# A change to a kernel

A Trainium2 kernel in Tile for eight cores. Each change is traced through the code before it is run; then its result is given, and at the end why.

## The inputs

From the reference program:

~~~python
kernel_name = 'mk_sandwich_d1_jaxref_r4_2db92d'
_drawn_inputs = setup_float32
def setup_float32(seed: int=0):
    np.random.seed(seed)
    _w = jnp.asarray
    def _L0_attn_setup():
        import jax, jax.numpy as jnp
        import numpy as np
        DIM = 256
        EPS = 1e-05
        def _layernorm(x, w, b):
            mu = jnp.mean(x, axis=-1, keepdims=True)
            var = jnp.mean(jnp.square(x - mu), axis=-1, keepdims=True)
            return (x - mu) * jax.lax.rsqrt(var + EPS) * w + b
        key = jax.random.key(0)
        ks = jax.random.split(key, 7)
        C = DIM
        x = jax.random.normal(ks[0], (4, 1024, C), dtype=jnp.float32)
        norm_w = jnp.ones((C,), dtype=jnp.float32)
        norm_b = jnp.zeros((C,), dtype=jnp.float32)
        s = 1.0 / np.sqrt(C)
        qkv_w = jax.random.uniform(ks[1], (3 * C, C), dtype=jnp.float32, minval=-s, maxval=s)
        qkv_b = jax.random.uniform(ks[2], (3 * C,), dtype=jnp.float32, minval=-s, maxval=s)
        proj_w = jax.random.uniform(ks[3], (C, C), dtype=jnp.float32, minval=-s, maxval=s)
        proj_b = jax.random.uniform(ks[4], (C,), dtype=jnp.float32, minval=-s, maxval=s)
        return {'x': x, 'norm_w': norm_w, 'norm_b': norm_b, 'qkv_w': qkv_w, 'qkv_b': qkv_b, 'proj_w': proj_w, 'proj_b': proj_b}
    _L0_attn_in = _L0_attn_setup()
    def _L0_ffn_setup():
        import jax, jax.numpy as jnp
        import numpy as np
        B, M, D = (4, 512, 256)
        N, P = (64, 32)
        key = jax.random.key(0)
        k1, k2, k3, k4 = jax.random.split(key, 4)
        x = jax.random.normal(k1, (B, M, D), dtype=jnp.float32)
        phi = jax.random.normal(k2, (D, N, P), dtype=jnp.float32) * (1.0 / np.sqrt(D))
        W = jax.random.normal(k3, (N, D, D), dtype=jnp.float32) * (1.0 / np.sqrt(D))
        b = jax.random.normal(k4, (N, D), dtype=jnp.float32) * 0.01
        return {'x': x, 'phi': phi, 'W': W, 'b': b}
    _L0_ffn_in = _L0_ffn_setup()
    _d = {'L0_attn_x': _L0_attn_in['x'], 'L0_attn_norm_w': _L0_attn_in['norm_w'], 'L0_attn_norm_b': _L0_attn_in['norm_b'], 'L0_attn_qkv_w': _L0_attn_in['qkv_w'], 'L0_attn_qkv_b': _L0_attn_in['qkv_b'], 'L0_attn_proj_w': _L0_attn_in['proj_w'], 'L0_attn_proj_b': _L0_attn_in['proj_b'], 'L0_ffn_phi': _L0_ffn_in['phi'], 'L0_ffn_W': _L0_ffn_in['W'], 'L0_ffn_b': _L0_ffn_in['b']}
    _x0 = _d['L0_attn_x']
    _d['L0_attn_x'] = jax.random.normal(jax.random.fold_in(jax.random.key(0), 1), (2, 2048, 256), dtype=_x0.dtype)
    del _x0
    return _d
def setup_float32(seed=0):
    import zlib
    import numpy as np
    out = dict(_drawn_inputs(seed))
    spreads = {'L0_attn_norm_w': (1.0, 0.2), 'L0_attn_norm_b': (0.0, 0.1)}
    factors = {'L0_attn_proj_b': 8.0, 'L0_ffn_b': 8.0}
    for name, (base, spread) in spreads.items():
        noise = np.random.default_rng([zlib.crc32(name.encode()), seed]).standard_normal(out[name].shape)
        drawn = base * np.exp(spread * noise) if base else spread * noise
        out[name] = jnp.asarray(drawn.astype(out[name].dtype))
    for name, factor in factors.items():
        out[name] = (out[name] * factor).astype(out[name].dtype)
    return out
def setup_inputs():
    return {k: jnp.asarray(v).astype(jnp.bfloat16) for k, v in setup_float32(0).items()}
~~~

## The kernel

This version passes the check below.

~~~python
from contextlib import ExitStack
from concourse import bass, mybir
from concourse.replica_groups import get_cc_xor_peer_info
GROUPS = [list(range(8))]
EPS = 1e-5
LIMIT = (24.0 / 16.0) ** 2
def input_shard_spec():
    cores = ("core_a", "core_b", "hbm")
    return {
        "L0_attn_x": (None, cores, None),
        "L0_ffn_W": (cores, None, None),
        "L0_ffn_b": (cores, None),
    }
def kernel(tc, ins, outs):
    nc = tc.nc
    bf = mybir.dt.bfloat16
    f32 = mybir.dt.float32
    A = mybir.ActivationFunctionType
    O = mybir.AluOpType
    E = mybir.EngineType
    x_d = ins["L0_attn_x"]
    out = outs[0]
    V, S_, G, P = nc.vector, nc.scalar, nc.gpsimd, nc.tensor
    with ExitStack() as es:
        cp = es.enter_context(tc.sbuf_pool(name="cp", bufs=1))
        wp = es.enter_context(tc.sbuf_pool(name="wp", bufs=2))
        pa = es.enter_context(tc.tile_pool(name="pa", bufs=2, space=bass.MemoryType.PSUM))
        pb = es.enter_context(tc.tile_pool(name="pb", bufs=3, space=bass.MemoryType.PSUM))
        py = es.enter_context(tc.tile_pool(name="py", bufs=1, space=bass.MemoryType.PSUM))
        def T(name, shape, dt=bf):
            return cp.tile(shape, dt, name=name)
        es.enter_context(tc.manual_schedule(engines={E.PE, E.DVE, E.Activation, E.SP, E.Pool}))
        x = T("x", [128, 4, 256])
        nc.sync.dma_start(out=x[:, 0:2, :], in_=x_d[0].rearrange("(j p) f -> p j f", p=128))
        nc.scalar.dma_start(out=x[:, 2:4, :], in_=x_d[1].rearrange("(j p) f -> p j f", p=128))
        qkv = T("qkv", [128, 6, 256])
        qkv_d = ins["L0_attn_qkv_w"].rearrange("(t p) c -> p t c", p=128)
        w_bc = T("w_bc", [128, 256])
        b_bc = T("b_bc", [128, 256])
        nc.sync.dma_start(out=b_bc[:], in_=ins["L0_attn_norm_b"][:].unsqueeze(0).to_broadcast([128, 256]))
        nc.sync.dma_start(out=qkv[:, 0:4, :], in_=qkv_d[:, 0:4, :])
        nc.sync.dma_start(out=w_bc[:], in_=ins["L0_attn_norm_w"][:].unsqueeze(0).to_broadcast([128, 256]))
        nc.sync.dma_start(out=qkv[:, 4:6, :], in_=qkv_d[:, 4:6, :])
        pw = T("pw", [128, 2, 256])
        nc.sync.dma_start(out=pw[:], in_=ins["L0_attn_proj_w"].rearrange("(t p) c -> p t c", p=128))
        qbias = T("qbias", [128, 6])
        nc.sync.dma_start(out=qbias[:], in_=ins["L0_attn_qkv_b"].rearrange("(t p) -> p t", p=128))
        pbz = T("pbz", [128, 256])
        G.memset(pbz[:], 0.0)
        nc.sync.dma_start(out=pbz[127:128, :], in_=ins["L0_attn_proj_b"][:].unsqueeze(0))
        phi = [T(f"phi{k}", [128, 2048]) for k in range(2)]
        phi_d = ins["L0_ffn_phi"].rearrange("(k p) n q -> p k (n q)", p=128)
        W = [T(f"W{k}", [128, 4, 2, 256]) for k in range(2)]
        W_d = ins["L0_ffn_W"].rearrange("n (k p) e -> p n k e", p=128)
        yb = T("yb", [128, 2, 256])
        zero = T("zero", [128, 512])
        V.memset(zero[:], 0.0)
        epst = T("epst", [128, 1], f32)
        V.memset(epst[:], EPS)
        warm = T("warm", [128, 1], f32)
        S_.activation(warm[:], epst[:], A.Sqrt)
        ident = T("ident", [128, 128])
        nident = T("nident", [128, 128])
        for tile_, val in ((ident, 1.0), (nident, -1.0)):
            G.memset(tile_[:], 0.0)
            G.affine_select(out=tile_[:], in_=tile_[:], pattern=[[-1, 128]], base=0,
                            channel_multiplier=1, compare_op=O.not_equal, fill=val)
        fin = [T(f"fin{t}", [128, 8, 256]) for t in range(4)]
        V.memset(fin[0][:, 1:8, :], 0.0)
        V.memset(fin[1][:, 1:8, :], 0.0)
        G.memset(fin[2][:, 1:8, :], 0.0)
        S_.copy(out=fin[3][:, 1:8, :], in_=zero[:, 0:256].unsqueeze(1).to_broadcast([128, 7, 256]))
        ones = T("ones", [128, 1])
        V.memset(ones[:], 1.0)
        mhalf = T("mhalf", [128, 2], f32)
        V.memset(mhalf[:], -0.5)
        gs = [T(f"gs{b}", [128, 8, 64]) for b in range(2)]
        gr = [T(f"gr{b}", [128, 8, 64]) for b in range(2)]
        tsb = T("tsb", [64, 256])
        tall = T("tall", [128, 4, 256])
        sls = [T(f"sls{g}", [128, 8, 256]) for g in range(4)]
        slr = [T(f"slr{g}", [128, 8, 256]) for g in range(4)]
        ysb = [T(f"ysb{q}", [128, 2, 256]) for q in range(2)]
        ey = [T(f"ey{q}", [128, 8, 2, 258]) for q in range(2)]
        for q in range(2):
            G.memset(ey[q][:, :, :, 256:258], 1.0)
        so = [g[:] for g in gr] + [tall[:]] + [s[:] for s in slr] + [e[:] for e in ey] + [f[:] for f in fin]
        cc = es.enter_context(tc.collective(replica_groups=GROUPS, shared_outs=so, sems=13))
        sems = cc.sems
        def dummy(n):
            wps = py.tile([128, 512], f32, name="wps", tag="y")
            for i in range(n):
                P.matmul(wps[:], lhsT=zero[:, 0:128], rhs=zero[:], start=i == 0, stop=i == n - 1)
        st = T("st", [128, 4, 6], f32)
        mv = T("mv", [128, 4, 2], f32)
        vv = T("vv", [128, 4], f32)
        rsq = T("rsq", [128, 4], f32)
        xm = [T(f"xm{t}", [128, 256]) for t in range(4)]
        ru = [T(f"ru{t}", [128, 256]) for t in range(4)]
        dummy(9)
        gp = []
        for h in range(2):
            p = slice(2 * h, 2 * h + 2)
            tt = (2 * h, 2 * h + 1)
            for t in tt:
                V.bn_stats(out=st[:, t, :], in_=x[:, t, :])
            for t in tt:
                V.bn_aggr(out=mv[:, t, :], in_=st[:, t, :])
            V.tensor_scalar(out=vv[:, p], in0=mv[:, p, 1], scalar1=1.0 + EPS, scalar2=EPS * EPS, op0=O.mult, op1=O.add)
            V.reciprocal(out=rsq[:, p], in_=vv[:, p])
            for t in tt[::-1]:
                S_.activation(xm[t][:, 255:256], vv[:, t:t + 1], A.Sqrt)
            for t in tt:
                V.tensor_scalar(out=xm[t][:, 0:255], in0=x[:, t, 0:255], scalar1=mv[:, t, 0:1], scalar2=None, op0=O.subtract)
            V.tensor_scalar(out=ru[tt[1]][:], in0=xm[tt[1]][:], scalar1=rsq[:, tt[1]:tt[1] + 1], scalar2=None, op0=O.mult)
            S_.activation(ru[tt[0]][:], xm[tt[0]][:], A.Identity, scale=rsq[:, tt[0]:tt[0] + 1])
            g_ = pa.tile([128, 2, 256], f32, name="gp", tag="a")
            gp.append(g_)
            for kc in range(2):
                for j in range(2):
                    P.matmul(g_[:, kc, :], lhsT=xm[tt[j]][:, kc * 128:kc * 128 + 128], rhs=ru[tt[j]][:],
                             start=j == 0, stop=j == 1)
        def gs_evac(b):
            o_ = gs[b][:].rearrange("p s (k j) -> p k s j", k=4)
            i_ = gp[b][:].rearrange("p k (c s j) -> p (k c) s j", c=2, s=8)
            if b == 0:
                S_.copy(out=o_, in_=i_)
            else:
                V.tensor_copy(out=o_, in_=i_)
            inc = cc.remote_dma_broadcast_einops(gr[b][:], gs[b][:], remote_sem=sems[b], rearrange="R p S f -> S p R f")
            cc.wait_inc(sems[b], inc, acquire=[gr[b][:]])
        junk = T("junk", [128, 6, 256])
        cb = T("cb", [128, 6], f32)
        s255 = T("s255", [128, 6], f32)
        qw = T("qw", [128, 6, 256])
        wt = T("wt", [128, 6, 256])
        for o in range(6):
            G.tensor_tensor(out=junk[:, o, :], in0=qkv[:, o, :], in1=b_bc[:], op=O.mult)
        def cbsum(o):
            S_.activation(junk[:, o, :], junk[:, o, :], A.Identity, accum_out=cb[:, o:o + 1])
        def fold_w(a, b):
            V.tensor_tensor(out=qw[:, a:b, :], in0=qkv[:, a:b, :], in1=w_bc[:].unsqueeze(1).to_broadcast([128, b - a, 256]), op=O.mult)
        def fold_s(a, b):
            V.tensor_copy(out=s255[:, a:b], in_=qw[:, a:b, 255])
        def fold_x(a, b):
            for o in range(a, b):
                V.tensor_scalar(out=wt[:, o, 0:255], in0=qw[:, o, 0:255], scalar1=s255[:, o:o + 1], scalar2=None, op0=O.subtract)
        def col255(a, b):
            V.tensor_tensor(out=wt[:, a:b, 255], in0=cb[:, a:b], in1=qbias[:, a:b], op=O.add)
        ve = T("ve", [128, 4], f32)
        rho = T("rho", [128, 4], f32)
        evv = T("evv", [128, 4], f32)
        diag = [T(f"diag{t}", [128, 128]) for t in range(4)]
        fold_w(0, 4)
        V.tensor_scalar(out=ve[:], in0=mv[:, :, 1], scalar1=EPS, scalar2=None, op0=O.add)
        gs_evac(0)
        gs_evac(1)
        fold_s(0, 4)
        V.reciprocal(out=ve[:], in_=ve[:])
        V.tensor_scalar(out=evv[:], in0=vv[:], scalar1=EPS, scalar2=None, op0=O.mult)
        fold_x(0, 4)
        V.tensor_tensor(out=ve[:], in0=ve[:], in1=vv[:], op=O.mult)
        for o in range(4):
            cbsum(o)
        S_.activation(rho[:], ve[:], A.Sqrt)
        cbsum(4)
        cbsum(5)
        nc.sync.dma_start(out=phi[0][:], in_=phi_d[:, 0, :])
        V.tensor_copy(out=phi[1][0:1, 0:1], in_=gs[1][0:1, 0, 0:1])
        nc.sync.dma_start(out=phi[1][:], in_=phi_d[:, 1, :])
        pwT = T("pwT", [128, 2, 256])
        ptp = pb.tile([128, 2, 256], bf, name="ptp", tag="b")
        for oc in range(2):
            for ec in range(2):
                P.transpose(ptp[:, oc, ec * 128:ec * 128 + 128], pw[:, ec, oc * 128:oc * 128 + 128], ident[:])
        utp = pb.tile([128, 2, 512], bf, name="utp", tag="b")
        xmT = T("xmT", [128, 2, 512])
        for kc in range(2):
            for t in range(4):
                P.transpose(utp[:, kc, t * 128:t * 128 + 128], xm[t][:, kc * 128:kc * 128 + 128], ident[:])
        dummy(4)
        fold_w(4, 6)
        fold_s(4, 6)
        col255(0, 4)
        fold_x(4, 6)
        ap_ = pb.tile([128, 2, 256], f32, name="ap", tag="b")
        Am = T("Am", [128, 2, 256])
        Qm = T("Qm", [128, 2, 256])
        S_.copy(out=pwT[:], in_=ptp[:])
        for ic in range(2):
            for oc in range(2):
                P.matmul(ap_[:, ic, :], lhsT=wt[:, oc, ic * 128:ic * 128 + 128], rhs=wt[:, 2 + oc, :],
                         start=oc == 0, stop=oc == 1)
        S_.mul(out=Am[:], in_=ap_[:], mul=1.0 / 16.0)
        gsum = T("gsum", [128, 2, 2, 32])
        g4 = [T(f"g4{b}", [128, 4, 64]) for b in range(2)]
        for b in range(2):
            V.tensor_tensor(out=g4[b][:], in0=gr[b][:, 0:4, :], in1=gr[b][:, 4:8, :], op=O.add)
        col255(4, 6)
        for b in range(2):
            V.tensor_tensor(out=g4[b][:, 0:2, :], in0=g4[b][:, 0:2, :], in1=g4[b][:, 2:4, :], op=O.add)
        for b in range(2):
            V.tensor_tensor(out=gsum[:, :, b, :], in0=g4[b][:, 0, :].rearrange("p (k j) -> p k j", k=2),
                            in1=g4[b][:, 1, :].rearrange("p (k j) -> p k j", k=2), op=O.add)
        V.tensor_copy(out=xmT[:], in_=utp[:])
        qp = pb.tile([128, 2, 256], f32, name="qp", tag="b")
        for ic in range(2):
            for oc in range(2):
                P.matmul(qp[:, ic, :], lhsT=wt[:, 4 + oc, ic * 128:ic * 128 + 128], rhs=pwT[:, oc, :],
                         start=oc == 0, stop=oc == 1)
        S_.copy(out=Qm[:], in_=qp[:])
        rps = [pa.tile([128, 512], f32, name=f"rp{j}", tag="a") for j in range(2)]
        Rm = [T(f"Rm{j}", [128, 512]) for j in range(2)]
        def rmm(jc):
            for ic in range(2):
                P.matmul(rps[jc][:], lhsT=Am[:, ic, jc * 128:jc * 128 + 128], rhs=xmT[:, ic, :], start=ic == 0, stop=ic == 1)
        tp = pb.tile([64, 256], f32, name="tp", tag="b")
        for kc in range(2):
            P.matmul(tp[:], lhsT=gsum[:, kc].rearrange("p b j -> p (b j)"), rhs=Qm[:, kc, :], start=kc == 0, stop=kc == 1)
        rmm(0)
        rmm(1)
        for t in range(4):
            G.tensor_tensor(out=diag[t][:], in0=ident[:], in1=rho[:, t:t + 1].to_broadcast([128, 128]), op=O.mult)
        V.tensor_copy(out=tsb[:], in_=tp[:])
        inc = 0
        for i in range(4):
            inc += cc.remote_dma_broadcast_einops(tall[:, i, :], tsb[16 * i:16 * i + 16, :], remote_sem=sems[2],
                                                  repeat="R p e -> S (R p) e")
        cc.wait_inc(sems[2], inc, acquire=[tall[:]])
        S_.copy(out=Rm[0][:], in_=rps[0][:])
        V.tensor_copy(out=Rm[1][:], in_=rps[1][:])
        for k in range(2):
            V.tensor_copy(out=W[k][0:1, 0, 0, 0:1], in_=tsb[0:1, 0:1])
            nc.sync.dma_start(out=W[k][:], in_=W_d[:, 4 * k:4 * k + 4])
        for i in range(4):
            nc.sync.dma_start(out=yb[32 * i:32 * i + 32, :, :],
                              in_=ins["L0_ffn_b"][i::4, :].unsqueeze(0).to_broadcast([32, 2, 256]))
        S_.activation(warm[:], epst[:], A.Exp)
        sqp = [T(f"sqp{k}", [128, 2048]) for k in range(2)]
        S_.activation(sqp[0][:], phi[0][:], A.Square)
        S_.activation(sqp[1][:, 1024:2048], phi[1][:, 1024:2048], A.Square)
        for h in range(2):
            c = slice(512 * h, 512 * h + 512)
            G.tensor_tensor(out=sqp[1][:, c], in0=phi[1][:, c], in1=phi[1][:, c], op=O.mult)
        x1 = [T(f"x1{t}", [128, 256]) for t in range(4)]
        z = [T(f"z{t}", [128, 256]) for t in range(4)]
        st2 = [T(f"st2{t}", [128, 6], f32) for t in range(4)]
        mv2 = [T(f"mv2{j}", [128, 2, 2], f32) for j in range(2)]
        v2 = [T(f"v2{j}", [128, 2], f32) for j in range(2)]
        r2 = [T(f"r2{j}", [128, 2], f32) for j in range(2)]
        v3 = [T(f"v3{t}", [128, 1], f32) for t in range(4)]
        r3 = [T(f"r3{t}", [128, 1], f32) for t in range(4)]
        mr2 = [T(f"mr2{j}", [128, 2], f32) for j in range(2)]
        m3 = [T(f"m3{j}", [128, 2], f32) for j in range(2)]
        sq3 = [T(f"sq3{t}", [128, 1], f32) for t in range(4)]
        junk3 = [T(f"junk3{b}", [128, 256]) for b in range(2)]
        zT = T("zT", [128, 2, 512])
        zd = [T(f"zd{j}", [128, 2, 128]) for j in range(2)]
        ops = {}
        for j in range(2):
            op_ = pa.tile([128, 2, 512], f32, name="op", tag="a")
            for b in range(2):
                t = 2 * b + j
                tok = slice(t * 128, t * 128 + 128)
                o_ = op_[:, b, 0:256]
                ops[t] = o_
                P.matmul(o_, lhsT=diag[t][:], rhs=x[:, t, :], start=True, stop=False)
                P.matmul(o_, lhsT=xmT[:, 1, tok], rhs=pbz[:], start=False, stop=False)
        for j in range(2):
            for b in range(2):
                t = 2 * b + j
                tok = slice(t * 128, t * 128 + 128)
                for kc in range(2):
                    P.matmul(ops[t], lhsT=Rm[kc][:, tok], rhs=tall[:, 2 * b + kc, :], start=False, stop=kc == 1)
        def pair(ap, j):
            return ap.rearrange("p (b j) -> p j b", j=2)[:, j]
        for j in range(2):
            for b in range(2):
                V.bn_stats(out=st2[2 * b + j][:], in_=ops[2 * b + j])
            for b in range(2):
                V.bn_aggr(out=mv2[j][:, b, :], in_=st2[2 * b + j][:])
            V.tensor_tensor(out=v2[j][:], in0=mv2[j][:, :, 1], in1=pair(evv[:], j), op=O.add)
            G.tensor_tensor(out=r2[j][:], in0=v2[j][:], in1=mhalf[:], op=O.pow)
        def x1_mm(j, b):
            t = 2 * b + j
            V.scalar_tensor_tensor(out=x1[t][:], in0=ops[t], scalar=r2[j][:, b:b + 1], in1=x[:, t, :], op0=O.mult, op1=O.add)
        def sq(j, b):
            t = 2 * b + j
            S_.activation(junk3[b][:], x1[t][:], A.Square, scale=-1.0, bias=m3[j][:, b:b + 1], accum_out=sq3[t][:])
        def ln3_var(j, b):
            t = 2 * b + j
            V.tensor_scalar(out=v3[t][:], in0=sq3[t][:], scalar1=1.0 / 256.0, scalar2=EPS, op0=O.mult, op1=O.add)
            G.tensor_tensor(out=r3[t][:], in0=v3[t][:], in1=mhalf[:, 0:1], op=O.pow)
        def z_mm(j, b):
            t = 2 * b + j
            V.tensor_scalar(out=z[t][:], in0=x1[t][:], scalar1=m3[j][:, b:b + 1], scalar2=r3[t][:], op0=O.subtract, op1=O.mult)
        def zdiff(j):
            zdp = pb.tile([128, 2, 128], f32, name="zdp", tag="b")
            for kc in range(2):
                c = slice(kc * 128, kc * 128 + 128)
                P.matmul(zdp[:, kc, :], lhsT=z[j][:, c], rhs=ident[:], start=True, stop=False)
                P.matmul(zdp[:, kc, :], lhsT=z[2 + j][:, c], rhs=nident[:], start=False, stop=True)
            return zdp
        for j in range(2):
            V.tensor_tensor(out=mr2[j][:], in0=mv2[j][:, :, 0], in1=r2[j][:], op=O.mult)
            x1_mm(j, 0)
            V.tensor_tensor(out=m3[j][:], in0=mr2[j][:], in1=pair(mv[:, :, 0], j), op=O.add)
            sq(j, 0)
            if j == 1:
                ln3_var(0, 0)
            x1_mm(j, 1)
            sq(j, 1)
        dummy(12)
        nrm = pb.tile([128, 16], f32, name="nrm", tag="b")
        for blk in range(16):
            for k in range(2):
                P.matmul(nrm[:, blk:blk + 1], lhsT=sqp[k][:, blk * 128:blk * 128 + 128], rhs=ones[:], start=k == 0, stop=k == 1)
        dummy(3)
        ln3_var(0, 1)
        z_mm(0, 0)
        ln3_var(1, 0)
        z_mm(0, 1)
        ln3_var(1, 1)
        zdp0 = zdiff(0)
        V.tensor_copy(out=zd[0][:], in_=zdp0[:])
        z_mm(1, 0)
        z_mm(1, 1)
        phv = [p_[:].rearrange("p (s g f) -> p g s f", s=8, g=4) for p_ in phi]
        ths = {}
        dps = {}
        sp = pb.tile([128, 4], f32, name="sp", tag="b")
        S = T("S", [128, 4], f32)
        def colsum():
            for b in range(2):
                for dc in range(2):
                    for j in range(2):
                        P.matmul(sp[:, 2 * b + dc:2 * b + dc + 1], lhsT=z[2 * b + j][:, dc * 128:dc * 128 + 128], rhs=ones[:],
                                 start=j == 0, stop=j == 1)
            V.tensor_scalar(out=S[:], in0=sp[:], scalar1=0.5, scalar2=None, op0=O.mult)
        def dmm(g, j):
            if j == 0:
                dps[g] = pa.tile([128, 2, 512], f32, name="dp", tag="a")
            dp = dps[g]
            for kc in range(2):
                P.matmul(dp[:, j, :], lhsT=zd[j][:, kc, :], rhs=phv[kc][:, g], start=kc == 0, stop=kc == 1)
            if j == 1:
                th = wp.tile([128, 2, 512], bf, name="th")
                S_.activation(th[:], dp[:], A.Tanh, scale=0.5)
                ths[g] = th
        def smm(g, b, dc):
            i = 2 * b + dc
            slp = pb.tile([128, 512], f32, name="slp", tag="b")
            for j in range(2):
                P.matmul(slp[:], lhsT=z[2 * b + j][:, dc * 128:dc * 128 + 128], rhs=ths[g][:, j, :], start=j == 0, stop=j == 1)
            dst = sls[g][:, :, i * 64:i * 64 + 64]
            src = slp[:].rearrange("p (s f) -> p s f", s=8)
            sg = 0.5 if b == 0 else -0.5
            if dc == 0:
                V.tensor_scalar(out=dst, in0=src, scalar1=sg, scalar2=S[:, i:i + 1], op0=O.mult, op1=O.add)
            else:
                S_.activation(dst, src, A.Identity, scale=sg, bias=S[:, i:i + 1])
        def ssend(g):
            inc = cc.remote_dma_broadcast_einops(slr[g][:], sls[g][:], remote_sem=sems[3 + g], rearrange="R p S f -> S p R f")
            cc.wait_inc(sems[3 + g], inc, acquire=[slr[g][:]])
        s4 = [T(f"s4{g}", [128, 4, 256]) for g in range(4)]
        ss = [T(f"ss{g}", [128, 256]) for g in range(4)]
        def slsum(g, k):
            if k == 0:
                V.tensor_tensor(out=s4[g][:], in0=slr[g][:, 0:4, :], in1=slr[g][:, 4:8, :], op=O.add)
            elif k == 1:
                V.tensor_tensor(out=s4[g][:, 0:2, :], in0=s4[g][:, 0:2, :], in1=s4[g][:, 2:4, :], op=O.add)
            else:
                V.tensor_tensor(out=ss[g][:], in0=s4[g][:, 0, :], in1=s4[g][:, 1, :], op=O.add)
        def ymm(q):
            yp = py.tile([128, 2, 256], f32, name="yp", tag="y")
            for b in range(2):
                for dc in range(2):
                    for i in range(4):
                        g = 2 * q + i // 2
                        h = i % 2
                        c0 = (2 * b + dc) * 64 + h * 32
                        n = 2 * g + h
                        P.matmul(yp[32 * i:32 * i + 32, b, :], lhsT=ss[g][:, c0:c0 + 32], rhs=W[n // 4][:, n % 4, dc, :],
                                 start=dc == 0, stop=dc == 1, tile_position=(0, 32 * i))
            V.tensor_tensor(out=ysb[q][:], in0=yp[:], in1=yb[:, q, :].unsqueeze(1).to_broadcast([128, 2, 256]), op=O.add)
            inc = cc.remote_dma_broadcast_einops(ey[q][:, :, :, 0:256], ysb[q][:], remote_sem=sems[7 + q], repeat="R p b e -> S p R b e")
            cc.wait_inc(sems[7 + q], inc, acquire=[ey[q][:]])
        PT = [T(f"PT{k}", [128, 2, 512]) for k in range(8)]
        def lT(k):
            lp = pa.tile([128, 2, 512], f32, name="lp", tag="a")
            for h in range(2):
                blk = 2 * k + h
                for kc in range(2):
                    P.matmul(lp[:, h, :], lhsT=phi[kc][:, blk * 128:blk * 128 + 128], rhs=zT[:, kc, :], start=kc == 0, stop=kc == 1)
            S_.activation(PT[k][:], lp[:], A.Exp)
        dmm(0, 0)
        zdp1 = zdiff(1)
        dmm(1, 0)
        V.tensor_copy(out=zd[1][:], in_=zdp1[:])
        dmm(0, 1)
        dmm(1, 1)
        colsum()
        nmax = T("nmax", [128, 1])
        V.tensor_reduce(out=nmax[:], in_=nrm[:], op=O.max, axis=mybir.AxisListType.X)
        ztp = pb.tile([128, 2, 512], bf, name="ztp", tag="b")
        for t in range(4):
            for kc in range(2):
                P.transpose(ztp[:, kc, t * 128:t * 128 + 128], z[t][:, kc * 128:kc * 128 + 128], ident[:])
        V.tensor_copy(out=zT[:], in_=ztp[:])
        order = ((0, 0), (0, 1), (1, 0), (1, 1))
        for g in range(2):
            for bd in order:
                smm(g, *bd)
            ssend(g)
            if g == 0:
                nrow = py.tile([1, 128], f32, name="nrow", tag="y")
                P.matmul(nrow[:], lhsT=nmax[:], rhs=ident[:], start=True, stop=True)
                ntop = T("ntop", [1, 1], f32)
                flag = T("flag", [1, 1], mybir.dt.int32)
                V.tensor_reduce(out=ntop[:], in_=nrow[:], op=O.max, axis=mybir.AxisListType.X)
                V.tensor_scalar(out=flag[:], in0=ntop[:], scalar1=LIMIT, scalar2=None, op0=O.is_gt)
            dmm(g + 2, 0)
            dmm(g + 2, 1)
        slsum(0, 0)
        smm(2, 0, 0)
        slsum(0, 1)
        smm(2, 0, 1)
        smm(2, 1, 0)
        slsum(0, 2)
        smm(2, 1, 1)
        ssend(2)
        for bd in order:
            smm(3, *bd)
        ssend(3)
        for k in range(3):
            slsum(1, k)
        lT(0)
        lT(1)
        ymm(0)
        lT(2)
        lT(3)
        for k in range(3):
            slsum(2, k)
        for k in range(3):
            slsum(3, k)
        lT(4)
        lT(5)
        ymm(1)
        lT(6)
        lT(7)
        unsafe = nc.values_load(flag[0:1, 0:1], engines=[E.PE, E.DVE, E.Activation], min_val=0, max_val=1)
        with tc.If(unsafe > 0):
            for t in range(4):
                lt = [pa.tile([128, 2, 512], f32, name="lt", tag="a") for _ in range(2)]
                mx = wp.tile([128, 2], f32, name="mx")
                nmx = wp.tile([128, 1], f32, name="nmx")
                et = wp.tile([128, 2048], bf, name="et")
                for h in range(2):
                    for i in range(2):
                        c = (2 * h + i) * 512
                        for kc in range(2):
                            P.matmul(lt[h][:, i, :], lhsT=zT[:, kc, t * 128:t * 128 + 128], rhs=phi[kc][:, c:c + 512], start=kc == 0, stop=kc == 1)
                    V.tensor_reduce(out=mx[:, h:h + 1], in_=lt[h][:].rearrange("p i f -> p (i f)"), op=O.max, axis=mybir.AxisListType.X)
                V.tensor_tensor(out=nmx[:], in0=mx[:, 0:1], in1=mx[:, 1:2], op=O.max)
                V.tensor_scalar(out=nmx[:], in0=nmx[:], scalar1=-1.0, scalar2=None, op0=O.mult)
                for h in range(2):
                    S_.activation(et[:, h * 1024:h * 1024 + 1024], lt[h][:].rearrange("p i f -> p (i f)"), A.Exp, bias=nmx[:])
                for h in range(2):
                    tr = pb.tile([128, 4, 2, 128], bf, name="tr", tag="b")
                    for k in range(4):
                        for q in range(2):
                            c = (8 * h + 2 * k + q) * 128
                            P.transpose(tr[:, k, q, :], et[:, c:c + 128], ident[:])
                    for k in range(4):
                        V.tensor_copy(out=PT[4 * h + k][:, :, t * 128:t * 128 + 128], in_=tr[:, k])
        S_.activation(warm[:], epst[:], A.Sqrt)
        for t in range(4):
            b, j = divmod(t, 2)
            V.tensor_scalar(out=x1[t][:], in0=x1[t][:], scalar1=mr2[j][:, b:b + 1], scalar2=None, op0=O.subtract)
        fps = {}
        def omm(t, q):
            if q == 0:
                pool, tag = (pb, "b") if t < 3 else (py, "y")
                fps[t] = pool.tile([128, 257], f32, name="fp", tag=tag)
            for k in range(8):
                P.matmul(fps[t][:], lhsT=PT[k][:, q, t * 128:t * 128 + 128], rhs=ey[q][:, k, t // 2, 0:257],
                         start=q == 0 and k == 0, stop=q == 1 and k == 7)
        st3 = [T(f"st3{t}", [128, 6], f32) for t in range(4)]
        mv3 = [T(f"mv3{t}", [128, 2], f32) for t in range(4)]
        ss3 = [T(f"ss3{t}", [128, 1], f32) for t in range(4)]
        sd3 = [T(f"sd3{t}", [128, 1], f32) for t in range(4)]
        r4 = [T(f"r4{t}", [128, 1], f32) for t in range(4)]
        fc = [T(f"fc{t}", [128, 256]) for t in range(4)]
        def norm(t):
            fp = fps[t]
            S_.activation(ss3[t][:], fp[:, 256:257], A.Square, scale=EPS ** 0.5)
            V.bn_stats(out=st3[t][:], in_=fp[:, 0:256])
            V.bn_aggr(out=mv3[t][:], in_=st3[t][:])
            S_.activation(sd3[t][:], mv3[t][:, 1:2], A.Sqrt, bias=ss3[t][:])
            V.tensor_scalar(out=fc[t][:], in0=fp[:, 0:256], scalar1=mv3[t][:, 0:1], scalar2=None, op0=O.subtract)
            V.reciprocal(out=r4[t][:], in_=sd3[t][:])
        def deliver(t):
            b, j = divmod(t, 2)
            V.scalar_tensor_tensor(out=fin[t][:, 0, :], in0=fc[t][:], scalar=r4[t][:], in1=x1[t][:], op0=O.mult, op1=O.add)
            masks = {}
            for arm in tc.SwitchCoreId([E.Pool], n=128):
                r = arm.logical % 8
                if r:
                    to = get_cc_xor_peer_info(arm.logical, r, node_id_4=arm.node_id_4)
                    cc.remote_dma(fin[t][:, r, :], fin[t][:, 0, :], remote_sem=sems[9 + t], pid=to.peer_pid,
                                  routing_id=to.peer_routing_id, dma_engine_mask=to.peer_dma_mask)
                else:
                    total = 0
                    for k in range(1, 8):
                        frm = get_cc_xor_peer_info(arm.logical + k, k, node_id_4=arm.node_id_4)
                        total += frm.peer_dma_mask.bit_count()
                    cc.wait_inc(sems[9 + t], total, acquire=[fin[t][:, 1:8, :]])
            nc.sync.dma_start(out=out[b].rearrange("(r j p) e -> j p r e", r=8, j=2)[j], in_=fin[t][:])
        for t, q in ((0, 0), (1, 0), (0, 1), (1, 1), (2, 0), (2, 1), (3, 0), (3, 1)):
            omm(t, q)
        for t in range(4):
            norm(t)
            deliver(t)
~~~

## The check

Each version is built for the chip and then run in the instruction-level simulator with its race detector on. The run must end, and the outputs must be finite and agree with the reference within bounds. A version can fail by a data race, a semaphore race, a deadlock, NaN or inf, wrong values, a read of memory that it has not written, or a refusal by the build. The simulator fills memory that was never written with NaN and refuses most reads of bytes that still belong to an earlier tile. Tile gives a tile its slot at its first write; tiles of one tag take their slots in the order in which the code first writes them, while other ready work may be reordered; a deadlock over slots is found when the kernel is built. The race detector takes semaphore waits and drains, with what follows from them, as order. Queue order serves between TensorE's matmuls and transposes, except in the row-tile case below; on another engine it does not order a compute instruction's write after an earlier compute instruction's read, whatever the distance. It also counts as data races, when nothing orders them, two engines on one PSUM bank and 32-partition quadrant, reads included; two matmuls from different row tiles of one tiling mode into one bank and quadrant; and two Pool instructions in which different Q7 cores both read or both write the same 16 partitions, the cores being counted from each operand's start partition. A wait on an engine's compute instruction covers its earlier compute instructions. Most reads of SBUF or PSUM bytes last written under another tensor's name are refused, padding included.

## Change 1, to the kernel above

~~~diff
--- before.py
+++ after.py
@@ -24,9 +24,13 @@
     with ExitStack() as es:
         cp = es.enter_context(tc.sbuf_pool(name="cp", bufs=1))
         wp = es.enter_context(tc.sbuf_pool(name="wp", bufs=2))
-        pa = es.enter_context(tc.tile_pool(name="pa", bufs=2, space=bass.MemoryType.PSUM))
-        pb = es.enter_context(tc.tile_pool(name="pb", bufs=3, space=bass.MemoryType.PSUM))
-        py = es.enter_context(tc.tile_pool(name="py", bufs=1, space=bass.MemoryType.PSUM))
+        psum = es.enter_context(tc.tile_pool(name="psum", bufs=1, space=bass.MemoryType.PSUM))
+        turns = {"a": 0, "b": 0, "y": 0}
+        def ps(tag, shape, name, dt=None):
+            n = {"a": 2, "b": 3, "y": 1}[tag]
+            i = turns[tag] % n
+            turns[tag] += 1
+            return psum.tile(shape, dt or f32, name=name, tag=f"{tag}{i}")
         def T(name, shape, dt=bf):
             return cp.tile(shape, dt, name=name)
         es.enter_context(tc.manual_schedule(engines={E.PE, E.DVE, E.Activation, E.SP, E.Pool}))
@@ -38,9 +42,9 @@
         w_bc = T("w_bc", [128, 256])
         b_bc = T("b_bc", [128, 256])
         nc.sync.dma_start(out=b_bc[:], in_=ins["L0_attn_norm_b"][:].unsqueeze(0).to_broadcast([128, 256]))
+        nc.sync.dma_start(out=qkv[:, 4:6, :], in_=qkv_d[:, 4:6, :])
+        nc.sync.dma_start(out=w_bc[:], in_=ins["L0_attn_norm_w"][:].unsqueeze(0).to_broadcast([128, 256]))
         nc.sync.dma_start(out=qkv[:, 0:4, :], in_=qkv_d[:, 0:4, :])
-        nc.sync.dma_start(out=w_bc[:], in_=ins["L0_attn_norm_w"][:].unsqueeze(0).to_broadcast([128, 256]))
-        nc.sync.dma_start(out=qkv[:, 4:6, :], in_=qkv_d[:, 4:6, :])
         pw = T("pw", [128, 2, 256])
         nc.sync.dma_start(out=pw[:], in_=ins["L0_attn_proj_w"].rearrange("(t p) c -> p t c", p=128))
         qbias = T("qbias", [128, 6])
@@ -68,8 +72,6 @@
         fin = [T(f"fin{t}", [128, 8, 256]) for t in range(4)]
         V.memset(fin[0][:, 1:8, :], 0.0)
         V.memset(fin[1][:, 1:8, :], 0.0)
-        G.memset(fin[2][:, 1:8, :], 0.0)
-        S_.copy(out=fin[3][:, 1:8, :], in_=zero[:, 0:256].unsqueeze(1).to_broadcast([128, 7, 256]))
         ones = T("ones", [128, 1])
         V.memset(ones[:], 1.0)
         mhalf = T("mhalf", [128, 2], f32)
@@ -84,11 +86,13 @@
         ey = [T(f"ey{q}", [128, 8, 2, 258]) for q in range(2)]
         for q in range(2):
             G.memset(ey[q][:, :, :, 256:258], 1.0)
+        for t in range(2, 4):
+            G.memset(fin[t][:, 1:8, :], 0.0)
         so = [g[:] for g in gr] + [tall[:]] + [s[:] for s in slr] + [e[:] for e in ey] + [f[:] for f in fin]
         cc = es.enter_context(tc.collective(replica_groups=GROUPS, shared_outs=so, sems=13))
         sems = cc.sems
         def dummy(n):
-            wps = py.tile([128, 512], f32, name="wps", tag="y")
+            wps = ps("y", [128, 512], "wps")
             for i in range(n):
                 P.matmul(wps[:], lhsT=zero[:, 0:128], rhs=zero[:], start=i == 0, stop=i == n - 1)
         st = T("st", [128, 4, 6], f32)
@@ -114,7 +118,7 @@
                 V.tensor_scalar(out=xm[t][:, 0:255], in0=x[:, t, 0:255], scalar1=mv[:, t, 0:1], scalar2=None, op0=O.subtract)
             V.tensor_scalar(out=ru[tt[1]][:], in0=xm[tt[1]][:], scalar1=rsq[:, tt[1]:tt[1] + 1], scalar2=None, op0=O.mult)
             S_.activation(ru[tt[0]][:], xm[tt[0]][:], A.Identity, scale=rsq[:, tt[0]:tt[0] + 1])
-            g_ = pa.tile([128, 2, 256], f32, name="gp", tag="a")
+            g_ = ps("a", [128, 2, 256], "gp")
             gp.append(g_)
             for kc in range(2):
                 for j in range(2):
@@ -134,7 +138,7 @@
         s255 = T("s255", [128, 6], f32)
         qw = T("qw", [128, 6, 256])
         wt = T("wt", [128, 6, 256])
-        for o in range(6):
+        for o in (4, 5, 0, 1, 2, 3):
             G.tensor_tensor(out=junk[:, o, :], in0=qkv[:, o, :], in1=b_bc[:], op=O.mult)
         def cbsum(o):
             S_.activation(junk[:, o, :], junk[:, o, :], A.Identity, accum_out=cb[:, o:o + 1])
@@ -151,77 +155,84 @@
         rho = T("rho", [128, 4], f32)
         evv = T("evv", [128, 4], f32)
         diag = [T(f"diag{t}", [128, 128]) for t in range(4)]
-        fold_w(0, 4)
+        fold_w(4, 6)
+        fold_s(4, 6)
         V.tensor_scalar(out=ve[:], in0=mv[:, :, 1], scalar1=EPS, scalar2=None, op0=O.add)
         gs_evac(0)
         gs_evac(1)
-        fold_s(0, 4)
         V.reciprocal(out=ve[:], in_=ve[:])
         V.tensor_scalar(out=evv[:], in0=vv[:], scalar1=EPS, scalar2=None, op0=O.mult)
-        fold_x(0, 4)
+        fold_x(4, 6)
         V.tensor_tensor(out=ve[:], in0=ve[:], in1=vv[:], op=O.mult)
-        for o in range(4):
-            cbsum(o)
-        S_.activation(rho[:], ve[:], A.Sqrt)
         cbsum(4)
         cbsum(5)
-        nc.sync.dma_start(out=phi[0][:], in_=phi_d[:, 0, :])
-        V.tensor_copy(out=phi[1][0:1, 0:1], in_=gs[1][0:1, 0, 0:1])
-        nc.sync.dma_start(out=phi[1][:], in_=phi_d[:, 1, :])
         pwT = T("pwT", [128, 2, 256])
-        ptp = pb.tile([128, 2, 256], bf, name="ptp", tag="b")
+        ptp = ps("b", [128, 2, 256], "ptp", bf)
         for oc in range(2):
             for ec in range(2):
                 P.transpose(ptp[:, oc, ec * 128:ec * 128 + 128], pw[:, ec, oc * 128:oc * 128 + 128], ident[:])
-        utp = pb.tile([128, 2, 512], bf, name="utp", tag="b")
+        S_.copy(out=pwT[:], in_=ptp[:])
+        col255(4, 6)
+        utp = ps("b", [128, 2, 512], "utp", bf)
         xmT = T("xmT", [128, 2, 512])
         for kc in range(2):
             for t in range(4):
                 P.transpose(utp[:, kc, t * 128:t * 128 + 128], xm[t][:, kc * 128:kc * 128 + 128], ident[:])
-        dummy(4)
-        fold_w(4, 6)
-        fold_s(4, 6)
-        col255(0, 4)
-        fold_x(4, 6)
-        ap_ = pb.tile([128, 2, 256], f32, name="ap", tag="b")
-        Am = T("Am", [128, 2, 256])
+        qp = ps("b", [128, 2, 256], "qp")
         Qm = T("Qm", [128, 2, 256])
-        S_.copy(out=pwT[:], in_=ptp[:])
-        for ic in range(2):
-            for oc in range(2):
-                P.matmul(ap_[:, ic, :], lhsT=wt[:, oc, ic * 128:ic * 128 + 128], rhs=wt[:, 2 + oc, :],
-                         start=oc == 0, stop=oc == 1)
-        S_.mul(out=Am[:], in_=ap_[:], mul=1.0 / 16.0)
-        gsum = T("gsum", [128, 2, 2, 32])
-        g4 = [T(f"g4{b}", [128, 4, 64]) for b in range(2)]
-        for b in range(2):
-            V.tensor_tensor(out=g4[b][:], in0=gr[b][:, 0:4, :], in1=gr[b][:, 4:8, :], op=O.add)
-        col255(4, 6)
-        for b in range(2):
-            V.tensor_tensor(out=g4[b][:, 0:2, :], in0=g4[b][:, 0:2, :], in1=g4[b][:, 2:4, :], op=O.add)
-        for b in range(2):
-            V.tensor_tensor(out=gsum[:, :, b, :], in0=g4[b][:, 0, :].rearrange("p (k j) -> p k j", k=2),
-                            in1=g4[b][:, 1, :].rearrange("p (k j) -> p k j", k=2), op=O.add)
-        V.tensor_copy(out=xmT[:], in_=utp[:])
-        qp = pb.tile([128, 2, 256], f32, name="qp", tag="b")
         for ic in range(2):
             for oc in range(2):
                 P.matmul(qp[:, ic, :], lhsT=wt[:, 4 + oc, ic * 128:ic * 128 + 128], rhs=pwT[:, oc, :],
                          start=oc == 0, stop=oc == 1)
         S_.copy(out=Qm[:], in_=qp[:])
-        rps = [pa.tile([128, 512], f32, name=f"rp{j}", tag="a") for j in range(2)]
+        S_.activation(rho[:], ve[:], A.Sqrt)
+        nc.sync.dma_start(out=phi[0][:], in_=phi_d[:, 0, :])
+        V.tensor_copy(out=phi[1][0:1, 0:1], in_=gs[1][0:1, 0, 0:1])
+        nc.sync.dma_start(out=phi[1][:], in_=phi_d[:, 1, :])
+        fold_w(0, 4)
+        gsum = T("gsum", [128, 2, 2, 32])
+        g4 = [T(f"g4{b}", [128, 4, 64]) for b in range(2)]
+        def gtree(b, k):
+            if k == 0:
+                V.tensor_tensor(out=g4[b][:], in0=gr[b][:, 0:4, :], in1=gr[b][:, 4:8, :], op=O.add)
+            elif k == 1:
+                V.tensor_tensor(out=g4[b][:, 0:2, :], in0=g4[b][:, 0:2, :], in1=g4[b][:, 2:4, :], op=O.add)
+            else:
+                V.tensor_tensor(out=gsum[:, :, b, :], in0=g4[b][:, 0, :].rearrange("p (k j) -> p k j", k=2),
+                                in1=g4[b][:, 1, :].rearrange("p (k j) -> p k j", k=2), op=O.add)
+        gtree(0, 0)
+        fold_s(0, 4)
+        gtree(0, 1)
+        fold_x(0, 1)
+        gtree(0, 2)
+        fold_x(1, 4)
+        for o in range(4):
+            cbsum(o)
+        dummy(9)
+        tp = ps("b", [64, 256], "tp")
+        for k in range(3):
+            gtree(1, k)
+        for kc in range(2):
+            P.matmul(tp[:], lhsT=gsum[:, kc].rearrange("p b j -> p (b j)"), rhs=Qm[:, kc, :], start=kc == 0, stop=kc == 1)
+        col255(0, 4)
+        V.tensor_copy(out=tsb[:], in_=tp[:])
+        ap_ = ps("b", [128, 2, 256], "ap")
+        Am = T("Am", [128, 2, 256])
+        for ic in range(2):
+            for oc in range(2):
+                P.matmul(ap_[:, ic, :], lhsT=wt[:, oc, ic * 128:ic * 128 + 128], rhs=wt[:, 2 + oc, :],
+                         start=oc == 0, stop=oc == 1)
+        S_.copy(out=xmT[:], in_=utp[:])
+        S_.mul(out=Am[:], in_=ap_[:], mul=1.0 / 16.0)
+        rps = [ps("a", [128, 512], f"rp{j}") for j in range(2)]
         Rm = [T(f"Rm{j}", [128, 512]) for j in range(2)]
         def rmm(jc):
             for ic in range(2):
                 P.matmul(rps[jc][:], lhsT=Am[:, ic, jc * 128:jc * 128 + 128], rhs=xmT[:, ic, :], start=ic == 0, stop=ic == 1)
-        tp = pb.tile([64, 256], f32, name="tp", tag="b")
-        for kc in range(2):
-            P.matmul(tp[:], lhsT=gsum[:, kc].rearrange("p b j -> p (b j)"), rhs=Qm[:, kc, :], start=kc == 0, stop=kc == 1)
         rmm(0)
         rmm(1)
         for t in range(4):
             G.tensor_tensor(out=diag[t][:], in0=ident[:], in1=rho[:, t:t + 1].to_broadcast([128, 128]), op=O.mult)
-        V.tensor_copy(out=tsb[:], in_=tp[:])
         inc = 0
         for i in range(4):
             inc += cc.remote_dma_broadcast_einops(tall[:, i, :], tsb[16 * i:16 * i + 16, :], remote_sem=sems[2],
@@ -258,7 +269,7 @@
         zd = [T(f"zd{j}", [128, 2, 128]) for j in range(2)]
         ops = {}
         for j in range(2):
-            op_ = pa.tile([128, 2, 512], f32, name="op", tag="a")
+            op_ = ps("a", [128, 2, 512], "op")
             for b in range(2):
                 t = 2 * b + j
                 tok = slice(t * 128, t * 128 + 128)
@@ -295,7 +306,7 @@
             t = 2 * b + j
             V.tensor_scalar(out=z[t][:], in0=x1[t][:], scalar1=m3[j][:, b:b + 1], scalar2=r3[t][:], op0=O.subtract, op1=O.mult)
         def zdiff(j):
-            zdp = pb.tile([128, 2, 128], f32, name="zdp", tag="b")
+            zdp = ps("b", [128, 2, 128], "zdp")
             for kc in range(2):
                 c = slice(kc * 128, kc * 128 + 128)
                 P.matmul(zdp[:, kc, :], lhsT=z[j][:, c], rhs=ident[:], start=True, stop=False)
@@ -311,7 +322,7 @@
             x1_mm(j, 1)
             sq(j, 1)
         dummy(12)
-        nrm = pb.tile([128, 16], f32, name="nrm", tag="b")
+        nrm = ps("b", [128, 16], "nrm")
         for blk in range(16):
             for k in range(2):
                 P.matmul(nrm[:, blk:blk + 1], lhsT=sqp[k][:, blk * 128:blk * 128 + 128], rhs=ones[:], start=k == 0, stop=k == 1)
@@ -321,6 +332,8 @@
         ln3_var(1, 0)
         z_mm(0, 1)
         ln3_var(1, 1)
+        nmax = T("nmax", [128, 1])
+        V.tensor_reduce(out=nmax[:], in_=nrm[:], op=O.max, axis=mybir.AxisListType.X)
         zdp0 = zdiff(0)
         V.tensor_copy(out=zd[0][:], in_=zdp0[:])
         z_mm(1, 0)
@@ -328,7 +341,7 @@
         phv = [p_[:].rearrange("p (s g f) -> p g s f", s=8, g=4) for p_ in phi]
         ths = {}
         dps = {}
-        sp = pb.tile([128, 4], f32, name="sp", tag="b")
+        sp = ps("b", [128, 4], "sp")
         S = T("S", [128, 4], f32)
         def colsum():
             for b in range(2):
@@ -339,7 +352,7 @@
             V.tensor_scalar(out=S[:], in0=sp[:], scalar1=0.5, scalar2=None, op0=O.mult)
         def dmm(g, j):
             if j == 0:
-                dps[g] = pa.tile([128, 2, 512], f32, name="dp", tag="a")
+                dps[g] = ps("a", [128, 2, 512], "dp")
             dp = dps[g]
             for kc in range(2):
                 P.matmul(dp[:, j, :], lhsT=zd[j][:, kc, :], rhs=phv[kc][:, g], start=kc == 0, stop=kc == 1)
@@ -349,7 +362,7 @@
                 ths[g] = th
         def smm(g, b, dc):
             i = 2 * b + dc
-            slp = pb.tile([128, 512], f32, name="slp", tag="b")
+            slp = ps("b", [128, 512], "slp")
             for j in range(2):
                 P.matmul(slp[:], lhsT=z[2 * b + j][:, dc * 128:dc * 128 + 128], rhs=ths[g][:, j, :], start=j == 0, stop=j == 1)
             dst = sls[g][:, :, i * 64:i * 64 + 64]
@@ -372,7 +385,7 @@
             else:
                 V.tensor_tensor(out=ss[g][:], in0=s4[g][:, 0, :], in1=s4[g][:, 1, :], op=O.add)
         def ymm(q):
-            yp = py.tile([128, 2, 256], f32, name="yp", tag="y")
+            yp = ps("y", [128, 2, 256], "yp")
             for b in range(2):
                 for dc in range(2):
                     for i in range(4):
@@ -387,7 +400,7 @@
             cc.wait_inc(sems[7 + q], inc, acquire=[ey[q][:]])
         PT = [T(f"PT{k}", [128, 2, 512]) for k in range(8)]
         def lT(k):
-            lp = pa.tile([128, 2, 512], f32, name="lp", tag="a")
+            lp = ps("a", [128, 2, 512], "lp")
             for h in range(2):
                 blk = 2 * k + h
                 for kc in range(2):
@@ -400,9 +413,7 @@
         dmm(0, 1)
         dmm(1, 1)
         colsum()
-        nmax = T("nmax", [128, 1])
-        V.tensor_reduce(out=nmax[:], in_=nrm[:], op=O.max, axis=mybir.AxisListType.X)
-        ztp = pb.tile([128, 2, 512], bf, name="ztp", tag="b")
+        ztp = ps("b", [128, 2, 512], "ztp", bf)
         for t in range(4):
             for kc in range(2):
                 P.transpose(ztp[:, kc, t * 128:t * 128 + 128], z[t][:, kc * 128:kc * 128 + 128], ident[:])
@@ -413,7 +424,7 @@
                 smm(g, *bd)
             ssend(g)
             if g == 0:
-                nrow = py.tile([1, 128], f32, name="nrow", tag="y")
+                nrow = ps("y", [1, 128], "nrow")
                 P.matmul(nrow[:], lhsT=nmax[:], rhs=ident[:], start=True, stop=True)
                 ntop = T("ntop", [1, 1], f32)
                 flag = T("flag", [1, 1], mybir.dt.int32)
@@ -451,7 +462,7 @@
         unsafe = nc.values_load(flag[0:1, 0:1], engines=[E.PE, E.DVE, E.Activation], min_val=0, max_val=1)
         with tc.If(unsafe > 0):
             for t in range(4):
-                lt = [pa.tile([128, 2, 512], f32, name="lt", tag="a") for _ in range(2)]
+                lt = [ps("a", [128, 2, 512], "lt") for _ in range(2)]
                 mx = wp.tile([128, 2], f32, name="mx")
                 nmx = wp.tile([128, 1], f32, name="nmx")
                 et = wp.tile([128, 2048], bf, name="et")
@@ -466,7 +477,7 @@
                 for h in range(2):
                     S_.activation(et[:, h * 1024:h * 1024 + 1024], lt[h][:].rearrange("p i f -> p (i f)"), A.Exp, bias=nmx[:])
                 for h in range(2):
-                    tr = pb.tile([128, 4, 2, 128], bf, name="tr", tag="b")
+                    tr = ps("b", [128, 4, 2, 128], "tr", bf)
                     for k in range(4):
                         for q in range(2):
                             c = (8 * h + 2 * k + q) * 128
@@ -480,8 +491,7 @@
         fps = {}
         def omm(t, q):
             if q == 0:
-                pool, tag = (pb, "b") if t < 3 else (py, "y")
-                fps[t] = pool.tile([128, 257], f32, name="fp", tag=tag)
+                fps[t] = ps("b" if t < 3 else "y", [128, 257], "fp")
             for k in range(8):
                 P.matmul(fps[t][:], lhsT=PT[k][:, q, t * 128:t * 128 + 128], rhs=ey[q][:, k, t // 2, 0:257],
                          start=q == 0 and k == 0, stop=q == 1 and k == 7)
~~~

### Trace

1. The hunks, in order.
 - Pools `pa`, `pb`, `py` become one `psum` pool with `bufs=1`; `ps` rotates tags a0-a1, b0-b2, y0.
 - Load order on SP: `qkv[:, 4:6]` and `qkv[:, 0:4]` swap places around `w_bc`.
 - The fills of `fin[2]`, `fin[3]` become Pool memsets after the `ey` memsets.
 - `dummy`, `gp` and the later PSUM tiles go through `ps`.
 - The `junk` products run in the order 4, 5, 0, 1, 2, 3.
 - The middle is reordered: the fold of 4:6, then `Qm`, then `gtree`, then `tp`, then `ap_`. `xmT` is copied on Scalar after the `ap_` matmuls in the text.
 - `nmax` moves before `zdiff(0)`.
 - `lt`, `tr`, `fp` go through `ps`.

2. PSUM space. The largest a tile is `[128, 2, 512]` f32, 4096 bytes, two banks; a0 and a1 make four. The b tiles are at most 2048 bytes (`utp`: 2·512·2; `slp`: 512·4; `tr`: 4·2·128·2), so three banks. y0 holds 2048 bytes, one bank. That totals 8 of 8 banks.

3. Rotation of b, counted by `ps` calls: `ptp` b0, `utp` b1, `qp` b2, `tp` b0, `ap` b1, `nrm` b2, `zdp0` b0, `sp` b1, `zdp1` b2, `ztp` b0, first `slp` b1. Sixteen `slp` end at call 25, eight `tr` at call 33. `fp` 0, 1, 2 are calls 34-36: b1, b2, b0. Three accumulators that stay open together get three slots, and `fp` 3 takes y0.

4. Does any b tile get first written before the former holder's last read in the text?
 - b0: `ptp` is read by `S_.copy(out=pwT[:], ...)` before `tp`; `tp` by the `tsb` copy before `zdp0`; `zdp0` by the `zd[0]` copy before `ztp`.
 - b2: `qp` is read by the `Qm` copy before `nrm`. `nrm` is now read by `nmax` before `zdiff(1)` writes `zdp1`; with the old position that read would have come later. `zdp1` is read by the `zd[1]` copy before the second `slp`.
 - b1: `utp` is read by `S_.copy(out=xmT[:], in_=utp[:])`, which stands after the four `ap_` matmuls. This one is open.

5. Is b1 a deadlock? The first `ap_` matmul on TensorE needs the release of `utp`, hence the Scalar copy to `xmT`. If each engine keeps its own order, the Scalar stream from `gs_evac(0)` to that copy is: `gs_evac(0)`, `cbsum(4)`, `cbsum(5)`, `pwT`, `Qm`, `rho`, `cbsum(0..3)`.
 - `pwT` needs `ptp`, and `Qm` needs `qp`; both sets of matmuls precede `ap_` on TensorE.
 - `qp` needs `wt` 4:6, written by Vector's `fold_x(4, 6)` and `col255(4, 6)`, which need `cb` 4, 5 from the Scalar instructions before `pwT`.
 - `rho` needs `ve`, early on Vector. `cbsum(0..3)` needs Pool's products.
 - The copy itself reads only `utp`, whose transposes precede `qp`.
 Nothing in that chain needs `ap_` or anything after it, and `S_.mul(out=Am[:]...)` comes after the copy on Scalar. So per-engine order has no cycle. Only a single total order over all engines would block; `manual_schedule(engines={...})` names a set of engines, which fits separate streams, though its body is not printed.

6. Vector and TensorE around it. Vector runs `fold_w(0,4)`, `gtree(0,*)` among folds, `gtree(1,*)`, `col255(0,4)`, then the `tsb` copy. `col255(0,4)` needs `cbsum(0..3)`, which follows `Qm` on Scalar and needs no later Vector result. `tp` needs `gsum` and `Qm`; both are produced before it. The `tsb` copy waits for `tp`, which precedes the blocked `ap_`. No loop closes here.

7. Who writes each value before its read? `fold_x(4,6)` reads `s255` 4:6 and `qw` 4:6, written by `fold_w(4,6)` and `fold_s(4,6)`. `fold_x(0,1)` and `fold_x(1,4)` together cover columns 0-3 after `fold_s(0,4)`. `wt[:, :, 255]` comes from both `col255` calls, each after its `cbsum`. `ap_` reads `wt` 0-3 after all of these. `gtree(b, 2)` for b = 0, 1 fills all of `gsum`. `rmm` reads `Am` and `xmT`, both written above it. `rho` precedes `diag`. Each read has a writer under its own name.

8. Tags a and y. `gp` a0, a1; `rp` a0, a1; `op` a0, a1; `dp` 0-3 alternate; `lp` 0-7 alternate; `lt` a0, a1 for each `t`. Each former tile's last read (evacuation, `Rm`, `x1_mm`, Tanh, Exp) stands above the next first write. On y0, `wps`, `nrow`, `yp`, `fp` 3 follow one another; `nrow` is read by `ntop` before `yp`, and `yp` by the `ysb` add. The deeper question of two engines in one bank at once is covered by the slot release, a dependency on all accessors.

9. The `fin` memsets. Could a peer's bytes land before them? They stand before `tc.collective(..., shared_outs=so, ...)`, and `fin` is in `so`, as the removed writes were. The ready signalling is not printed. Elements 1:8 are still fully written for all four tiles, and slot 0 is written by `deliver`. Both memsets start at partition 0, so each Q7 core writes its own partitions. `zero` remains in use by `dummy`.

10. The load swap. The three loads write disjoint tiles or ranges, and consumers wait on completion. `phi[1]` still gets its one-element Vector write from `gs[1]`, after `gs_evac(1)`, and then the load over it. The order within SP has no reader that loses a wait.

11. The moved `nmax` on Vector waits for the `nrm` matmuls, which need `sqp` from Scalar and Pool. Pool's squares precede the `r2` and `r3` powers in its stream. `sqp[0]` is on Scalar ahead of `sq`. TensorE reaches `zdiff(0)` after `nrm` and `dummy(3)`, needing `z` already issued on Vector before `nmax`. There is no cycle.

12. Operand rules. The Scalar copy of bf16 `utp` from PSUM to SBUF is a read at element alignment, which the Trainium skill's PSUM page allows for any dtype. The `gtree` adds are SBUF to SBUF at partition 0. Pool touches no PSUM.

13. Weighing. The riskiest new access is the `ap_` matmul into b1 while `utp` awaits its copy. The line closing it is `S_.copy(out=xmT[:], in_=utp[:])`, whose Scalar predecessors need nothing from `ap_`. The remaining doubt is a build that refuses a first write standing above the old tile's last read. The forecast is a pass.

Verdict before the run: it passes the check (chance of passing: 77 in 100).

### Result

The version passed the check.

## Why change 1 passed

A near version deadlocked:

~~~text
concourse.bass_interp.DeadlockException: Deadlock detected!
Tile zdp_543 (needed by I-544, InstMatmult from kernel.py::312) is waiting for a slot of tag 'b2' of pool 'psum' (bufs=1); all of that tag's slots are held by nrm_469.
If the tiles on a line above must be live at the same time, raise bufs= for their tag or give some of them another tag.
Core 0, ins I-545, InstMatmult from kernel.py::313 deadlocked waiting for instruction I-544, InstMatmult from kernel.py::312 to start in instruction I-545
Core 0, ins I-546, InstMatmult from kernel.py::312 deadlocked waiting for instruction I-545, InstMatmult from kernel.py::313 to start in instruction I-546
[cut]
~~~

From that version to this one:

~~~diff
--- before.py
+++ after.py
@@ -333,4 +333,6 @@
         z_mm(0, 1)
         ln3_var(1, 1)
+        nmax = T("nmax", [128, 1])
+        V.tensor_reduce(out=nmax[:], in_=nrm[:], op=O.max, axis=mybir.AxisListType.X)
         zdp0 = zdiff(0)
         V.tensor_copy(out=zd[0][:], in_=zdp0[:])
@@ -412,6 +414,4 @@
         dmm(1, 1)
         colsum()
-        nmax = T("nmax", [128, 1])
-        V.tensor_reduce(out=nmax[:], in_=nrm[:], op=O.max, axis=mybir.AxisListType.X)
         ztp = ps("b", [128, 2, 512], "ztp", bf)
         for t in range(4):
~~~

The riskiest place is slot b2. `ps` picks a tag at the call, so the b calls run `nrm` b2, `zdp0` b0, `sp` b1, `zdp1` b2: `zdiff(1)` must have `nrm`'s slot, which is freed only after `nrm`'s last reader, the `nmax` reduce. That reduce now stands before `zdiff(0)`, so Vector issues it before the `zd[0]` and `zd[1]` copies. It needs only the `nrm` matmuls, which precede `zdiff(0)` on TensorE.

The near version differs only in having that reduce after `colsum()`. There Vector must first do `V.tensor_copy(out=zd[1][:], in_=zdp1[:])`, which needs `zdp1`, which needs b2, which needs the reduce behind that copy. The message shows the slot wait: a `zdp` waits for 'b2', "held by nrm_469". By the rotation it is the second `zdp`, and the cycle is found when the kernel is built.

The kernel before the change had the reduce equally late, but three shared "b" buffers: `zdp0`, `zdp1` and `sp` could take, at their first writes, the two slots that `nrm` did not hold.

The `utp` slot b1 has a textually late reader too, but `S_.copy(out=xmT[:], in_=utp[:])` waits on nothing from `ap_` on Scalar, so the slot is released.

On a chip. No chip run of this version is shown, and a pass in the simulator leaves that open.

The trace in hindsight. The forecast was right. Step 4 decided it: "`nrm` is now read by `nmax` before `zdiff(1)` writes `zdp1`", with `nrm` and `zdp1` both on b2, as step 3 counts; step 11 then clears the reduce's own inputs. The last sentence of step 8 is too broad: a slot release orders successive tiles, while `norm` reads one live `fp` bank on Scalar and on Vector, and that pair is kept apart by the dependency tracking within the tile. Counted from zero, the calls of step 3 hold: `slp` 10 to 25, `tr` 26 to 33, `fp` 34 to 36. Step 13 ranks `ap_` on b1 as the riskiest access, while the near run shows b2 was the place that breaks; both were closed by printed lines. The pass settles its doubt about a first write standing above the old tile's last read: that builds when neither an engine's order nor a dependency closes a cycle. Steps 5 and 9 leaned on unprinted code, the body of `manual_schedule` and the ready signalling.

To carry over. When a shared PSUM tag is split into fixed single-slot tags chosen at the call, list which tile inherits each slot and check that the old tile's last reader is not queued behind, on its own engine, an instruction that needs the new tile.
